# Tail of the second attention layer: more tiles finished singly, and the last tile split by columns across matmul, normalisation and output DMA

A Trainium2 kernel in raw Bass, reviewed for correctness before it was run.

## The reference

~~~python
import numpy as np
import jax
import jax.numpy as jnp
def _softmax(x, axis=-1):
    return jax.nn.softmax(x, axis=axis)
def _gelu(x):
    return jax.nn.gelu(x, approximate=True)
def _silu(x):
    return jax.nn.silu(x)
def _sigmoid(x):
    return jax.nn.sigmoid(x)
def _layernorm(x, axis=-1, eps=1e-05):
    m = jnp.mean(x, axis=axis, keepdims=True)
    v = jnp.var(x, axis=axis, keepdims=True)
    return (x - m) / jnp.sqrt(v + eps)
def _scatter_add(tgt, idx, src, axis=0):
    return tgt.at[idx].add(src)
def _segment_sum(src, seg, n):
    return jax.ops.segment_sum(src, seg, n)
kernel_name = 'mk_gnn_resnorm_d2_gnn_r8_e07649'
def setup_inputs(seed: int=0):
    np.random.seed(seed)
    _w = jnp.asarray
    def _rec_inputs():
        import jax
        import jax.numpy as jnp
        _gk = jax.random.key(seed)
        x = -0.0001126 + 1 * jax.random.normal(jax.random.fold_in(_gk, 1), (1250, 768), jnp.float32)
        _s = jax.random.randint(jax.random.fold_in(_gk, 2), (20000,), 0, 1250, jnp.int32)
        _d = jax.random.randint(jax.random.fold_in(_gk, 3), (20000,), 0, 1250, jnp.int32)
        _loop = jnp.arange(1250, dtype=jnp.int32)
        src = jnp.concatenate([_s, _d, _loop])
        dst = jnp.concatenate([_d, _s, _loop])
        _o = jnp.argsort(dst, stable=True)
        src = src[_o]
        dst = dst[_o]
        return (x, src, dst)
    x, src, dst = _rec_inputs()
    def _L0_gnn_setup():
        import jax, jax.numpy as jnp
        import numpy as np
        N_NODES = 1250
        N_EDGES = 12500
        DIM = 768
        key = jax.random.key(seed)
        k1, k2, k3, k4 = jax.random.split(key, 4)
        x = jax.random.normal(k1, (N_NODES, DIM), dtype=jnp.float32)
        edge_index = jax.random.randint(k2, (2, N_EDGES), 0, N_NODES, dtype=jnp.int32)
        W = jax.random.normal(k3, (DIM, DIM), dtype=jnp.float32) / np.sqrt(DIM)
        b = jnp.zeros((DIM,), dtype=jnp.float32)
        return {'x': x, 'edge_index': edge_index, 'W': W, 'b': b}
    _L0_gnn_all = _L0_gnn_setup()
    _L0_gnn_in = {k: v for k, v in _L0_gnn_all.items() if k in ('W', 'b')}
    del _L0_gnn_all
    def _L1_gnn_setup():
        import jax, jax.numpy as jnp
        import numpy as np
        N_NODES = 2500
        N_EDGES = 20000
        IN_DIM = 768
        HID = 256
        HEADS = 4
        OUT_DIM = 768
        LN_EPS = 1e-05
        def _add_self_loops(edge_index, n):
            loop = jnp.arange(n, dtype=edge_index.dtype)
            return jnp.concatenate([edge_index, jnp.stack([loop, loop])], axis=1)
        def gat_conv(x, edge_index, W, a_src, a_dst, bias, heads, out_ch, concat):
            n = x.shape[0]
            ei = _add_self_loops(edge_index, n)
            src, dst = (ei[0], ei[1])
            xl = (x @ W).reshape(n, heads, out_ch)
            alpha_src = jnp.einsum('nhc,hc->nh', xl, a_src)
            alpha_dst = jnp.einsum('nhc,hc->nh', xl, a_dst)
            e = jax.nn.leaky_relu(alpha_src[src] + alpha_dst[dst], 0.2)
            m = jax.ops.segment_max(e, dst, num_segments=n)
            e = jnp.exp(e - m[dst])
            s = jax.ops.segment_sum(e, dst, num_segments=n)
            alpha = e / (s[dst] + 1e-16)
            msg = xl[src] * alpha[:, :, None]
            out = jax.ops.segment_sum(msg, dst, num_segments=n)
            out = out.reshape(n, heads * out_ch) if concat else out.mean(axis=1)
            return out + bias
        def layer_norm(x, g, b):
            mu = jnp.mean(x, axis=-1, keepdims=True)
            var = jnp.var(x, axis=-1, keepdims=True)
            return (x - mu) * jax.lax.rsqrt(var + LN_EPS) * g + b
        key = jax.random.key(seed)
        ks = jax.random.split(key, 16)
        s = 0.02
        HC = HID * HEADS
        return {'x': jax.random.normal(ks[0], (N_NODES, IN_DIM), jnp.float32), 'edge_index': jax.random.randint(ks[1], (2, N_EDGES), 0, N_NODES, jnp.int64 if jax.config.jax_enable_x64 else jnp.int32), 'W1': jax.random.normal(ks[2], (IN_DIM, HC), jnp.float32) * s, 'a_src1': jax.random.normal(ks[3], (HEADS, HID), jnp.float32) * s, 'a_dst1': jax.random.normal(ks[4], (HEADS, HID), jnp.float32) * s, 'b1': jnp.zeros((HC,), jnp.float32), 'g1': jnp.ones((HC,), jnp.float32), 'be1': jnp.zeros((HC,), jnp.float32), 'Wr1': jax.random.normal(ks[5], (IN_DIM, HC), jnp.float32) * s, 'br1': jnp.zeros((HC,), jnp.float32), 'W2': jax.random.normal(ks[6], (HC, OUT_DIM), jnp.float32) * s, 'a_src2': jax.random.normal(ks[7], (1, OUT_DIM), jnp.float32) * s, 'a_dst2': jax.random.normal(ks[8], (1, OUT_DIM), jnp.float32) * s, 'b2': jnp.zeros((OUT_DIM,), jnp.float32), 'g2': jnp.ones((OUT_DIM,), jnp.float32), 'be2': jnp.zeros((OUT_DIM,), jnp.float32), 'Wr2': jax.random.normal(ks[9], (HC, OUT_DIM), jnp.float32) * s, 'br2': jnp.zeros((OUT_DIM,), jnp.float32)}
    _L1_gnn_all = _L1_gnn_setup()
    _L1_gnn_in = {k: v for k, v in _L1_gnn_all.items() if k in ('W1', 'a_src1', 'a_dst1', 'b1', 'g1', 'be1', 'Wr1', 'br1', 'W2', 'a_src2', 'a_dst2', 'b2', 'g2', 'be2', 'Wr2', 'br2')}
    del _L1_gnn_all
    return {'x': x, 'src': src, 'dst': dst, 'L0_gnn_W': _L0_gnn_in['W'], 'L0_gnn_b': _L0_gnn_in['b'], 'L1_gnn_W1': _L1_gnn_in['W1'], 'L1_gnn_a_src1': _L1_gnn_in['a_src1'], 'L1_gnn_a_dst1': _L1_gnn_in['a_dst1'], 'L1_gnn_b1': _L1_gnn_in['b1'], 'L1_gnn_g1': _L1_gnn_in['g1'], 'L1_gnn_be1': _L1_gnn_in['be1'], 'L1_gnn_Wr1': _L1_gnn_in['Wr1'], 'L1_gnn_br1': _L1_gnn_in['br1'], 'L1_gnn_W2': _L1_gnn_in['W2'], 'L1_gnn_a_src2': _L1_gnn_in['a_src2'], 'L1_gnn_a_dst2': _L1_gnn_in['a_dst2'], 'L1_gnn_b2': _L1_gnn_in['b2'], 'L1_gnn_g2': _L1_gnn_in['g2'], 'L1_gnn_be2': _L1_gnn_in['be2'], 'L1_gnn_Wr2': _L1_gnn_in['Wr2'], 'L1_gnn_br2': _L1_gnn_in['br2']}
def reference(x, src, dst, L0_gnn_W, L0_gnn_b, L1_gnn_W1, L1_gnn_a_src1, L1_gnn_a_dst1, L1_gnn_b1, L1_gnn_g1, L1_gnn_be1, L1_gnn_Wr1, L1_gnn_br1, L1_gnn_W2, L1_gnn_a_src2, L1_gnn_a_dst2, L1_gnn_b2, L1_gnn_g2, L1_gnn_be2, L1_gnn_Wr2, L1_gnn_br2):
    import jax
    import jax.numpy as jnp
    def _L0_gnn_ref(x, edge_index, W, b):
        import jax, jax.numpy as jnp
        import numpy as np
        N_NODES = 1250
        N_EDGES = 12500
        DIM = 768
        n = x.shape[0]
        loop = jnp.arange(n, dtype=edge_index.dtype)
        src = jnp.concatenate([edge_index[0], loop])
        dst = jnp.concatenate([edge_index[1], loop])
        deg = jax.ops.segment_sum(jnp.ones_like(dst, dtype=x.dtype), dst, num_segments=n)
        deg_inv_sqrt = jnp.where(deg > 0, jax.lax.rsqrt(deg), 0.0)
        norm = deg_inv_sqrt[src] * deg_inv_sqrt[dst]
        h = x @ W
        msg = h[src] * norm[:, None]
        out = jax.ops.segment_sum(msg, dst, num_segments=n)
        return out + b
    def _L1_gnn_ref(x, edge_index, W1, a_src1, a_dst1, b1, g1, be1, Wr1, br1, W2, a_src2, a_dst2, b2, g2, be2, Wr2, br2):
        import jax, jax.numpy as jnp
        import numpy as np
        N_NODES = 2500
        N_EDGES = 20000
        IN_DIM = 768
        HID = 256
        HEADS = 4
        OUT_DIM = 768
        LN_EPS = 1e-05
        def _add_self_loops(edge_index, n):
            loop = jnp.arange(n, dtype=edge_index.dtype)
            return jnp.concatenate([edge_index, jnp.stack([loop, loop])], axis=1)
        def gat_conv(x, edge_index, W, a_src, a_dst, bias, heads, out_ch, concat):
            n = x.shape[0]
            ei = _add_self_loops(edge_index, n)
            src, dst = (ei[0], ei[1])
            xl = (x @ W).reshape(n, heads, out_ch)
            alpha_src = jnp.einsum('nhc,hc->nh', xl, a_src)
            alpha_dst = jnp.einsum('nhc,hc->nh', xl, a_dst)
            e = jax.nn.leaky_relu(alpha_src[src] + alpha_dst[dst], 0.2)
            m = jax.ops.segment_max(e, dst, num_segments=n)
            e = jnp.exp(e - m[dst])
            s = jax.ops.segment_sum(e, dst, num_segments=n)
            alpha = e / (s[dst] + 1e-16)
            msg = xl[src] * alpha[:, :, None]
            out = jax.ops.segment_sum(msg, dst, num_segments=n)
            out = out.reshape(n, heads * out_ch) if concat else out.mean(axis=1)
            return out + bias
        def layer_norm(x, g, b):
            mu = jnp.mean(x, axis=-1, keepdims=True)
            var = jnp.var(x, axis=-1, keepdims=True)
            return (x - mu) * jax.lax.rsqrt(var + LN_EPS) * g + b
        h0 = x
        h = gat_conv(x, edge_index, W1, a_src1, a_dst1, b1, HEADS, HID, True)
        h = layer_norm(h, g1, be1)
        h = jax.nn.relu(h)
        h = h + (h0 @ Wr1 + br1)
        h1 = h
        h = gat_conv(h, edge_index, W2, a_src2, a_dst2, b2, 1, OUT_DIM, False)
        h = layer_norm(h, g2, be2)
        h = h + (h1 @ Wr2 + br2)
        return h
    edge_index = jnp.stack([src, dst])
    x = _layernorm(x + _L0_gnn_ref(x, edge_index, L0_gnn_W, L0_gnn_b), axis=-1)
    x = _layernorm(x + _L1_gnn_ref(x, edge_index, L1_gnn_W1, L1_gnn_a_src1, L1_gnn_a_dst1, L1_gnn_b1, L1_gnn_g1, L1_gnn_be1, L1_gnn_Wr1, L1_gnn_br1, L1_gnn_W2, L1_gnn_a_src2, L1_gnn_a_dst2, L1_gnn_b2, L1_gnn_g2, L1_gnn_be2, L1_gnn_Wr2, L1_gnn_br2), axis=-1)
    return x
_drawn_inputs = setup_inputs
def setup_inputs(seed=0):
    import zlib
    import numpy as np
    out = dict(_drawn_inputs(seed))
    spreads = {'L0_gnn_b': (0.0, 0.1),
     'L1_gnn_b1': (0.0, 0.1),
     'L1_gnn_g1': (1.0, 0.2),
     'L1_gnn_be1': (0.0, 0.1),
     'L1_gnn_br1': (0.0, 0.1),
     'L1_gnn_b2': (0.0, 0.1),
     'L1_gnn_g2': (1.0, 0.2),
     'L1_gnn_be2': (0.0, 0.1),
     'L1_gnn_br2': (0.0, 0.1)}
    factors = {'L1_gnn_a_dst1': 6.031, 'L1_gnn_a_src2': 3.175, 'L1_gnn_a_dst2': 6.371}
    for name, (base, spread) in spreads.items():
        noise = np.random.default_rng([zlib.crc32(name.encode()), seed]).standard_normal(out[name].shape)
        drawn = base * np.exp(spread * noise) if base else spread * noise
        out[name] = jnp.asarray(drawn.astype(out[name].dtype))
    for name, factor in factors.items():
        out[name] = (out[name] * factor).astype(out[name].dtype)
    return out
~~~

## The kernel before

This version passed the check below.

Parts that the change does not touch are left out, as marked.

~~~python
from contextlib import ExitStack
import concourse.bass as bass
from concourse import mybir
P = 128
N = 1250
T = -(-N // P)
NP = T * P
LAST = N - (T - 1) * P
E = 41250
ET = -(-E // P)
D = 768
KD = D // P
H, HID = 4, 256
HC = H * HID
KH = HC // P
HS = HID + 2
XS = D + 2
WSCALE = 64.0
LN_EPS = 1e-5
SOFTMAX_EPS = 1e-16
SLOPE = 0.2
NEG_BIG = -3e38
WD = 32
NB = NP // WD
SUBS = P // WD
G = 10
GP = G // 2
ETP = -(-ET // G) * G
IOTAS = 8
TAIL = 3
G_SHIFT = 18
G_INVERSE = -(-2 ** G_SHIFT // G)
EG = -(-ET // P)
KS = 2 * NP
PAD_DST = 2000
RANGE_BIG = 1024.0
F16_EXACT = 2048
C1 = 5
W1C = C1 * P
PSLOTS = 5
ESLOTS = 3
EVICT_AT = 3
LN_AT, LN_STEP = 5, 7
TR_AFTER, LOW_AFTER = 3, 10
W2_AT = (17, 18, 19, 27, 28, 29, 30, 38)
WR1_AT = {5: (0,), 6: (1, 2), 7: (3,), 8: (4, 5)}
C2 = 2
W2C = C1 * P
HALVES = T // C1
E2SLOTS, F2SLOTS = 4, 2
AHEAD = 2
R2_AFTER = {0: 3, 4: 4, 7: 5, 10: 6, 13: 7, 16: 8, 19: 9}
KB = 1024
def gnn_program(nc, x, src, dst, W0, b0, W1, a_src1, a_dst1, b1, g1, be1, Wr1, br1,
                W2, a_src2, a_dst2, b2, g2, be2, Wr2, br2, out):
    dt = mybir.dt
    f32, f16, bf16, i32, i16, u16 = dt.float32, dt.float16, dt.bfloat16, dt.int32, dt.int16, dt.uint16
    ALU, AX, ACT = mybir.AluOpType, mybir.AxisListType, mybir.ActivationFunctionType
    ds = bass.ds
    bytes_of = {f32: 4, i32: 4, f16: 2, bf16: 2, i16: 2, u16: 2}
    with ExitStack() as ctx:
        def sem(name):
            return ctx.enter_context(nc.semaphore(name))
        ARENA = 207 * KB
        arena = ctx.enter_context(nc.sbuf_tensor("arena", [P, ARENA // 4], f32))
        psum = ctx.enter_context(nc.psum_tensor("psum", [P, 8 * 512], f32))
        def at(byte, shape, dtype, parts=P):
            n = 1
            for s in shape:
                n *= s
            size = n * bytes_of[dtype]
            assert byte % 4 == 0 and byte + size <= ARENA, (byte, shape)
            v = arena[0:parts, byte // 4:byte // 4 + -(-size // 4)]
# ... lines 74 to 84 left out
            v = at(pos, shape, dtype, parts)
            n = 1
            for s in shape:
                n *= s
            pos += -(-n * bytes_of[dtype] // 4) * 4
            return v
        ident = small([P], f32)
        ident_w = small([P + P - WD], f16)
        ident_h = ident_w[:, P - WD:]
        ones_h = small([2], f16)
        half = small([T], f32)
        flag_i = small([1], i32)
        over = small([1], f32)
        ones_f = small([1], f32)
        deg = small([T], f32)
        deg_hi = small([T], f32)
        dinv = small([T], f32)
        stats = small([2, 6], f32)
        mv = small([2], f32)
        veps = small([1], f32)
        rstd = small([1], f32)
        stats2 = small([C2, 2 * 6], f32)
        mv2 = small([C2, 2], f32)
        veps2 = small([C2], f32)
        rstd2 = small([C2], f32)
        late_pos = pos
        asd_w = small([8, T], f32)
        asd = small([8, T], f32)
        as_s = small([4, T], f32)
        mx = small([4, T], f32)
        zz = small([4, T], f32)
        mm = small([4, T], f32)
        uv = small([8, T], f32)
        ssum = small([C1], f32)
        rsum = small([C1], f32)
        range_i = small([2 * NB], i32, 1)
        n_groups = small([NB], i32, 1)
        thr = small([2], f32, NB)
        span = small([2], f32, NB)
        endm1 = small([1], f32, NB)
        tmm = small([2, EG], f32)
        rows_sb = small([P], f32, 80)
        assert pos <= 4 * KB, pos
        par_rows = at(4 * KB, [4, HC], f32)
        CT = at(20 * KB, [T, NP], u16)
# ... lines 130 to 234 left out
        x1_d = nc.dram_tensor("x1_scratch", [T, P, D], f32).ap()
        r1_d = nc.dram_tensor("r1_scratch", [T, P, HC], f32).ap()
        r2_d = nc.dram_tensor("r2_scratch", [T, P, D], f32).ap()
        neg_d = nc.dram_tensor("neg_scratch", [P, T * NP], bf16).ap()
        as_d = nc.dram_tensor("as_scratch", [8 * NP], f32).ap()
        uv_d = nc.dram_tensor("uv_scratch", [8 * NP], f32).ap()
        def everywhere(row):
            return row.rearrange("(a n) -> a n", a=1).to_broadcast([P, row.shape[0]])
        S = {n: sem(n) for n in """
# ... lines 244 to 277 left out
        W_ROWS = [(W0, KD), (W1, KD), (Wr1, KD), (W2, KH), (Wr2, KH)]
        W_FIRST = [sum(k for _, k in W_ROWS[:i]) for i in range(5)]
        W_STAGE = [wst0, wst1, wstr1, wst2, wstr2]
        W_PARTS = [[[hi[:, k, :] for k in range(kn)], [lo[:, k, :] for k in range(kn)]]
# ... lines 282 to 284 left out
        def _(sp):
            full = ET - 1
            sp.wait_ge(S["pads"], 2)
            for a, b in ((src, src_i), (dst, dst_i)):
                sp.dma_start(b[:, 0:2, :], a[0:2 * P * P].rearrange("(g p e) -> p g e", g=2, p=P)).then_inc(S["edges"], 16)
                sp.dma_start(b[0:full - 2 * P, 2, :], a[2 * P * P:full * P].rearrange("(p e) -> p e", e=P)).then_inc(S["edges"], 16)
                sp.dma_start(b[full - 2 * P:full - 2 * P + 1, 2, 0:E - full * P],
                             a[full * P:E].rearrange("(p e) -> p e", p=1)).then_inc(S["edges"], 16)
            def weights(i, ks=None):
                for k in ks if ks is not None else range(W_ROWS[i][1]):
                    q = W_FIRST[i] + k
# ... lines 296 to 301 left out
            for t in range(T):
# ... lines 303 to 306 left out
                else:
                    sp.wait_ge(S["pads"], 3)
                    sp.dma_start(x_sb[0:LAST, t, :], x[t * P:N, :]).then_inc(S[f"x_in{t}"], 16)
            sp.wait_ge(S["h_done"], T)
            weights(1)
# ... lines 312 to 319 left out
            def rows(c, h):
                sp.wait_ge(S["uv_free"], c * H + h + 1)
                for part in range(2):
                    sp.dma_start(uv_row[h % 2][part],
                                 everywhere(uv_d[(part * H + h) * NP + c * W1C:(part * H + h) * NP + (c + 1) * W1C])).then_inc(S[f"uvr{h % 2}"], 16)
            for t in range(T):
                if t == T - 1:
# ... lines 327 to 365 left out
            sp.wait_ge(S["xl2_done"], T)
            for t in range(T):
                sp.dma_start(neg2[t], neg_d[:, t * NP:(t + 1) * NP]).then_inc(S[f"neg_in{t}"], 16)
            sp.wait_ge(S["as2_ok"], 1)
            for name, row, slot in (("par_br2", br2, 3), ("par_be2", be2, 2)):
                sp.dma_start(par_rows[:, slot, 0:D], everywhere(row)).then_inc(S[name], 16)
            for t in range(T):
                sp.wait_ge(S["r2_sb"], t + 1)
                sp.dma_start(r2_d[t], r2_st[t % 2]).then_inc(S[f"r2_out{t % 2}"], 16)
                if t + 2 < T:
                    sp.dma_start(xb_ld[t % 2], x1_d[t + 2]).then_inc(S[f"xb_in{t % 2}"], 16)
            sp.wait_ge(S["r2_out0"], 16 * (T // 2))
            sp.wait_ge(S["r2_out1"], 16 * (T // 2))
            sp.sem_inc(S["out_dma"], 16)
            for t in range(T):
                if t >= 2:
                    sp.wait_ge(S["r2_used"], t - 1)
                sp.dma_start(r2_ld[t % 2], r2_d[t]).then_inc(S[f"r2_in{t % 2}"], 16)
                if t >= 1:
                    sp.wait_ge(S["out_ok"], t)
                    sp.dma_start(out[(t - 1) * P:t * P, :], y3[(t - 1) % 2]).then_inc(S["out_dma"], 16)
            sp.wait_ge(S["out_ok"], T)
            sp.dma_start(out[(T - 1) * P:N, :], y3[(T - 1) % 2][0:LAST]).then_inc(S["out_dma"], 16)
            sp.wait_ge(S["out_dma"], 16 * (T + 1))
        @block.gpsimd
        def _(pool):
            pool.memset(src_i[:, 2, :], 0).then_inc(S["pads"], 1)
            pool.memset(dst_i[:, 2, :], PAD_DST).then_inc(S["pads"], 1)
            loose = dict(channel_multiplier=0, allow_small_or_imprecise_dtypes=True)
            pool.iota(key_io[:, 0].rearrange("p (k w) c -> p k w c", k=T), [[KS, T], [1, WD], [0, 2]], base=0,
                      channel_multiplier=0).then_inc(S["iotas"], 1)
            pool.iota(lo_io, [[1, P], [0, 2]], base=0, channel_multiplier=0).then_inc(S["iotas"], 1)
            for c in range(2):
                pool.iota(thr[:, c:c + 1], [[0, 1]], base=c * WD, channel_multiplier=WD,
                          allow_small_or_imprecise_dtypes=True).then_inc(S["iotas"], 1)
            pool.iota(t_io, [[1, EG * P]], base=0, **loose).then_inc(S["iotas"], 1)
            pool.memset(ident, 0.0).then_inc(S["ident_ok"], 1)
            pool.memset(ident_w, 0.0).then_inc(S["ident_ok"], 1)
            pool.wait_ge(S["ident_ok"], 2)
            for m, shift in ((ident, 0), (ident_w, P - WD)):
                pool.affine_select(out=m, in_=m, compare_op=ALU.not_equal, fill=1.0, base=shift,
                                   pattern=[[-1, P + shift]], channel_multiplier=1).then_inc(S["ident_ok"], 1)
            pool.memset(x_sb[:, T - 1, :], 0.0).then_inc(S["pads"], 1)
            pool.memset(zero_h, 0.0).then_inc(S["iotas"], 1)
# ... lines 410 to 412 left out
            def param(name, row, slot, n=HC):
                pool.dma_start(par_rows[:, slot, 0:n], everywhere(row)).then_inc(S[name], 16)
            flat = "h c -> (h c)"
            pool.wait_ge(S["blk_done"], NB)
# ... lines 417 to 440 left out
            for t in range(T):
                pool.wait_ge(S["r1_read"], t + 3)
                pool.tensor_tensor(r_st[t % 2], r_st[t % 2], par_rows[:, 3, :], ALU.add).then_inc(S["r1_sb"], 1)
                if t == 3:
                    for h in (2, 3):
# ... lines 446 to 448 left out
            param("par_be1", be1, 0)
            pool.wait_ge(S["r1_sb"], T)
            param("par_a2s", a_src2.rearrange(flat), 3, D)
            param("par_a2d", a_dst2.rearrange(flat), 2, D)
            pool.sem_inc(S["ln_rstd"], 1)
            for t in range(T):
                pool.wait_ge(S["ln_var"], t + 1)
                pool.wait_ge(S["ln_rstd"], t + 1)
                pool.tensor_tensor(rstd, veps, half[:, 0:1], ALU.pow).then_inc(S["ln_rstd"], 1)
                if t == C1 - 1:
                    pool.wait_ge(S["p_free"], 2 * H * T)
                    pool.wait_ge(S["w_lo"], W_FIRST[4])
                    pool.memset(xl2_hi[:, :, D:D + 2], 1.0).then_inc(S["xl2_ones"], 1)
            pool.wait_ge(S["h1_ok"], T)
            param("par_g2", g2, 1, D)
            param("par_b2", b2, 0, D)
            pool.sem_inc(S["ln2_rstd"], 1)
            def root(n, js):
                pool.wait_ge(S["ln2_var"], n + 1)
                pool.wait_ge(S["ln2_rstd"], n + 1)
                pool.tensor_tensor(rstd2[:, js], veps2[:, js], half[:, js], ALU.pow).then_inc(S["ln2_rstd"], 1)
            with pool.Fori(0, T // C2 - 1) as c:
                root(c * 2, slice(0, C2))
                root(c * 2 + 1, slice(0, C2))
            for j in range(C2):
                for m in range(2):
                    root(2 * (T // C2 - 1) + 2 * j + m, slice(j, j + 1))
        @block.tensor
        def _(pe):
            pe.wait_ge(S["ident_ok"], 4)
            pe.wait_ge(S["keys_prep"], 4)
            for g in range(EG):
                pe.transpose(p_key[:, g * P:(g + 1) * P], key_f[:, g, :], ident)
                last = pe.transpose(p_lo3[:, g * P:(g + 1) * P], lo_f[:, g, :], ident)
            last.then_inc(S["keys_tr"], 1)
            for g in range(EG):
                for m, o in enumerate((p_min, p_max)):
                    last = pe.matmul(o[:, g * P:(g + 1) * P], tmm[:, m, g:g + 1].to_broadcast([P, NB]), ident,
                                     start=True, stop=True)
            last.then_inc(S["tile_rows"], 1)
            def transposes(t):
                pe.wait_ge(S[f"x_in{t}"], 16)
                if t >= 2:
                    pe.wait_ge(S["h_read"], t - 1)
                else:
                    pe.wait_ge(S["ident_ok"], 4)
                for k in range(KD):
                    last = pe.transpose(p_out[t % 2][:, k * P:(k + 1) * P], x_sb[:, t, k * P:(k + 1) * P], ident)
                last.then_inc(S["x_tr"], 1)
            transposes(0)
            transposes(1)
            pe.wait_ge(S["ranges_f"], 1)
            for c in range(2):
                last = pe.matmul(p_rng[:, c * NB:(c + 1) * NB], span[:, c:c + 1], ident[0:NB, 0:NB], start=True, stop=True)
            last.then_inc(S["ranges_t"], 1)
            def product(o, lhs, rhs, t, kn, width, ks=None):
                for k in ks or range(kn):
                    for n, part in enumerate(lhs):
# ... lines 507 to 512 left out
            def project_nodes(t, ks):
# ... lines 514 to 517 left out
                if KD - 1 in ks:
                    last.then_inc(S["h_done"], 1)
            rounds = pe.alloc_register("pe_rounds")
            counts = [pe.alloc_register(f"pe_groups{i}") for i in range(2)]
            def count_block(b):
# ... lines 523 to 528 left out
                with pe.Fori(0, end):
                    pe.wait_ge(S[f"keys_ready{slot}"], counts[slot])
                    for i in range(G):
                        last = pe.matmul(p_c[slot], ring_lo[slot][:, i // 2, :, i % 2], ring_key[slot][:, i // 2, :, i % 2],
                                         start=False, stop=False)
                    last.then_inc(S[f"keys_free{slot}"], 1)
                    pe.reg_add(counts[slot], counts[slot], 1)
                t, row = b // SUBS, b % SUBS * WD
                pe.matmul(p_c[slot][:, t * WD:(t + 1) * WD], ident_w[0:WD, P - WD - row:2 * P - WD - row], ident_h[0:WD, 0:WD],
                          start=False, stop=True).then_inc(S["blk_done"], 1)
            def degrees(t):
                for n, made in ((0, "blk_free"), (1, "clo_ok")):
                    pe.wait_ge(S[made], t + 1 if n else (t + 1) * SUBS)
                    for k in range(T):
                        c = c_lo[:, t, k, :] if n else c_hi[:, k, t * P:(t + 1) * P]
                        last = pe.matmul(p_deg[:, n * T + t:n * T + t + 1], c, ones_h[:, 0:1], start=(k == 0), stop=(k == T - 1))
                last.then_inc(S["deg_done"], 1)
            project_nodes(0, range(KD))
            pe.wait_ge(S["ranges_i"], 1)
# ... lines 548 to 587 left out
            def masks():
                pe.wait_ge(S["gcn_read"], T + 2)
                for t in range(T):
                    if t >= 2:
                        pe.wait_ge(S["neg_ok"], t - 1)
                    for k in range(T):
                        last = pe.transpose(p_neg[t % 2][:, k * P:(k + 1) * P], c_hi[:, k, t * P:(t + 1) * P], ident_h)
                    last.then_inc(S["neg_tr"], 1)
                pe.wait_ge(S["neg_ok"], T)
            pe.wait_ge(S["gcn_read"], T + 1)
            pe.sem_inc(S["x1t_lo_ok"], 2)
            pe.sem_inc(S["xl_read"], 2)
            for what, t in X1_ORDER:
                if what == "tr":
                    pe.wait_ge(S["x1_ok"], t + 1)
                    pe.wait_ge(S["x1t_lo_ok"], t + 1)
                    for k in range(KD):
                        last = pe.transpose(p_tr[t % 2][:, k * P:(k + 1) * P], x1_sb[:, t, k * P:(k + 1) * P], ident)
                    last.then_inc(S["x1_tr"], 1)
                    if t == 1:
                        masks()
# ... lines 609 to 644 left out
            def h1_transposes(t):
# ... lines 646 to 648 left out
                for k in range(KH):
                    last = pe.transpose(p_h[:, k * P:(k + 1) * P], att[t][:, k * P:(k + 1) * P], ident)
                last.then_inc(S["h1_tr"], 1)
            def attend1(n):
                ch, k = n // T, n % T
                pe.wait_ge(S["pf_ok"], n + 1)
                for j in range(C1):
                    if k == 0 and ch:
                        pe.wait_ge(S["att_read"], (ch - 1) * C1 + j + 1)
                    last = pe.matmul(p_att[:, j, 0:HID + 1], pf[n % PSLOTS][:, j * P:(j + 1) * P],
                                     xl[ch % H][:, k, 0:HID + 1], start=(k == 0), stop=(k == T - 1))
                last.then_inc(S["p_free"], 1)
            for n in range(H * T):
                attend1(n)
# ... lines 663 to 677 left out
            for t in range(T):
# ... lines 679 to 683 left out
                if t == 0:
                    pe.wait_ge(S["as2_ok"], 1)
                    rows_of(asd[:, 0, :], range(8), p_as2[0])
                    rows_of(asd[:, 0, :], range(8, T), p_as2[1]).then_inc(S["as2_rows"], 1)
                elif t in (3, 4):
                    half = t - 3
                    pe.wait_ge(S["uv2_ok"], 1)
                    if half:
                        pe.wait_ge(S["uvr2"], 2)
                    for part in range(2):
                        last = rows_of(uv[:, part, :], range(half * C1, (half + 1) * C1), p_row2[part])
                    last.then_inc(S["uv2_rows"], 1)
                product2(p_x[t % 2], t, W_PARTS[4], range(KH // 2, KH)).then_inc(S["r2_done"], 1)
            pe.wait_ge(S["xl2_ones"], 1)
            pe.wait_ge(S["uvr2"], 2 * HALVES)
            for t in range(T):
                c, j = t // C2, t % C2
                if t in (1, 2):
                    pe.wait_ge(S["r2_sb"], T - 2 + t)
                if c >= 2:
                    pe.wait_ge(S["att2_read"], c - 1)
                for k in range(T):
                    n = t // C1 * T + k
                    if t % C1 == 0:
                        pe.wait_ge(S["pl2_ok"], n + 1)
                    for m, (p, xl2, w) in enumerate(((pp_hi, xl2_hi, D + 1), (pp_hi, xl2_lo, D), (pp_lo, xl2_hi, D + 1))):
                        for a, b in ((0, 512), (512, w)):
                            last = pe.matmul(p_att2[c % 2][:, j, a:b], p[n][:, t % C1 * P:(t % C1 + 1) * P], xl2[:, k, a:b],
                                             start=(k == 0 and m == 0), stop=(k == T - 1 and m == 2))
                last.then_inc(S["att2_done"], 1)
        @block.scalar
        def _(act):
            def cast(out_, in_, signal, scale=1.0):
                act.activation(out_, in_, ACT.Copy, scale=scale).then_inc(signal, 1)
            def weights(i, ks=None):
                for k in ks if ks is not None else range(W_ROWS[i][1]):
                    q = W_FIRST[i] + k
                    act.wait_ge(S[f"w_in{q % 6}"], 16 * (q // 6 + 1))
                    cast(W_PARTS[i][0][k], W_STAGE[i][k % len(W_STAGE[i])], S["w_hi"], WSCALE)
            def xt_high(t):
                act.wait_ge(S["x_tr"], t + 1)
                cast(xt_hi[:, :, t * P:(t + 1) * P], p_out[t % 2].rearrange("p (k n) -> p k n", k=KD), S["xt_hi_ok"])
            xt_high(0)
            xt_high(1)
            weights(0)
            for t in range(T):
                act.wait_ge(S["h_done"], t + 1)
                cast(h_sb[:, t, :], p_out[t % 2], S["h_read"], 1 / WSCALE)
                for j in range(SUBS):
                    b = t * SUBS + j
                    act.wait_ge(S["blk_done"], b + 1)
# ... lines 735 to 766 left out
            def evict(ch):
                act.wait_ge(S["rsum_ok"], ch + 1)
                for j in range(C1):
                    act.activation(att[ch // H * C1 + j][:, ch % H * HID:(ch % H + 1) * HID], p_att[:, j, 0:HID], ACT.Copy,
                                   scale=rsum[:, j:j + 1]).then_inc(S["att_read"], 1)
            def exps(n):
                ch, k, s = n // T, n % T, n % ESLOTS
# ... lines 774 to 808 left out
            def exps2(n):
# ... lines 810 to 812 left out
                if n >= E2SLOTS:
                    act.wait_ge(S["pl2_ok"], n - E2SLOTS + 1)
                if n >= F2SLOTS:
                    act.wait_ge(S["g2_ok"], n - F2SLOTS + 1)
# ... lines 817 to 835 left out
        def _(dve):
            steps_done, enter_loop, leave_loop = step_count()
            def weights(i, ks=None):
                for k in ks if ks is not None else range(W_ROWS[i][1]):
                    q = W_FIRST[i] + k
                    dve.wait_ge(S[f"w_in{q % 6}"], 16 * (q // 6 + 1))
                    dve.wait_ge(S["w_hi"], q + 1)
                    dve.scalar_tensor_tensor(W_PARTS[i][1][k], W_STAGE[i][k % len(W_STAGE[i])], WSCALE, W_PARTS[i][0][k],
                                             ALU.mult, ALU.subtract).then_inc(S["w_lo"], 1)
            dve.wait_ge(S["edges"], 96)
            dve.tensor_copy(dst_f, dst_i).then_inc(S["dve"], 1)
            dve.wait_ge(S["dve"], steps_done(1))
            dve.tensor_scalar(hi_i, src_i, 7, None, ALU.arith_shift_right).then_inc(S["dve"], 1)
            dve.wait_ge(S["dve"], steps_done(1))
            dve.tensor_scalar(lo_i, src_i, P - 1, None, ALU.bitwise_and).then_inc(S["dve"], 1)
            dve.wait_ge(S["dve"], steps_done(1))
            dve.scalar_tensor_tensor(key_f, hi_i, float(KS), dst_f, ALU.mult, ALU.add).then_inc(S["keys_prep"], 1)
            dve.tensor_copy(lo_f, lo_i).then_inc(S["keys_prep"], 1)
            dve.tensor_reduce(tmm[:, 0, :], dst_f, axis=AX.X, op=ALU.min).then_inc(S["keys_prep"], 1)
            dve.tensor_reduce(tmm[:, 1, :], dst_f, axis=AX.X, op=ALU.max).then_inc(S["keys_prep"], 1)
            dve.wait_ge(S["iotas"], 1)
            for j in range(1, SUBS):
                dve.tensor_scalar(key_io[:, j], key_io[:, 0], float(j * WD), None, ALU.add).then_inc(S["dve"], 1)
            dve.wait_ge(S["keys_tr"], 1)
            for shift in range(2):
# ... lines 861 to 864 left out
            dve.wait_ge(S["iotas"], IOTAS)
            dve.tensor_scalar(r_a, p_max, thr[:, 0:1], None, ALU.is_ge).then_inc(S["dve"], 1)
            dve.wait_ge(S["dve"], steps_done(1))
            dve.scalar_tensor_tensor(r_b, p_min, thr[:, 1:2], r_a, ALU.is_lt, ALU.mult).then_inc(S["dve"], 1)
            dve.wait_ge(S["dve"], steps_done(1))
            dve.scalar_tensor_tensor(r_c, r_b, -RANGE_BIG, t_io, ALU.mult, ALU.add).then_inc(S["dve"], 1)
            dve.wait_ge(S["dve"], steps_done(1))
            dve.scalar_tensor_tensor(r_d, t_io, 1.0, r_b, ALU.add, ALU.mult).then_inc(S["dve"], 1)
            dve.wait_ge(S["dve"], steps_done(1))
            dve.tensor_reduce(span[:, 0:1], r_c, axis=AX.X, op=ALU.min).then_inc(S["dve"], 1)
            dve.wait_ge(S["dve"], steps_done(1))
            dve.tensor_reduce(span[:, 1:2], r_d, axis=AX.X, op=ALU.max).then_inc(S["dve"], 1)
            dve.wait_ge(S["dve"], steps_done(1))
            dve.tensor_scalar(span[:, 0:1], span[:, 0:1], RANGE_BIG, None, ALU.add).then_inc(S["dve"], 1)
            dve.wait_ge(S["dve"], steps_done(1))
            dve.tensor_scalar(span[:, 1:2], span[:, 1:2], 1.0, None, ALU.max).then_inc(S["dve"], 1)
            dve.wait_ge(S["dve"], steps_done(1))
            dve.tensor_scalar(endm1, span[:, 1:2], -1.0, None, ALU.add).then_inc(S["dve"], 1)
            dve.wait_ge(S["dve"], steps_done(1))
            dve.tensor_tensor(span[:, 0:1], span[:, 0:1], endm1, ALU.min).then_inc(S["ranges_f"], 1)
# ... lines 885 to 1012 left out
            for what, t in X1_ORDER:
# ... lines 1014 to 1019 left out
                else:
# ... lines 1021 to 1024 left out
                    for i, pair in enumerate(xl_pairs):
                        cols = slice(2 * i * HID, 2 * (i + 1) * HID)
                        ins = dve.scalar_tensor_tensor(pair[:, :, t, 0:HID], p_x[t % 2][:, cols].rearrange("p (h n) -> p h n", h=2), 1 / WSCALE,
                                                       par_rows[:, 2, cols].rearrange("p (h n) -> p h n", h=2), ALU.mult, ALU.add)
                    ins.then_inc(S["xl_read"], 1)
                    weights(2, WR1_AT.get(t, ()))
            dve.wait_ge(S["dve"], steps_done())
            dve.tensor_scalar(asd, asd_w, 1 / WSCALE, None, ALU.mult).then_inc(S["as_ok"], 1)
            dve.wait_ge(S["as_ok"], 1)
            dve.tensor_scalar(as_s, asd[:, 0:H, :], SLOPE, None, ALU.mult).then_inc(S["dve"], 1)
            dve.wait_ge(S["dve"], steps_done(1))
            dve.wait_ge(S["as_tr"], 1)
# ... lines 1037 to 1049 left out
            def shifts(heads, signal):
                ad, z, m = asd[:, heads:2 * heads, :], zz[:, 0:heads, :], mm[:, 0:heads, :]
                dve.tensor_tensor(z, mx[:, 0:heads, :], ad, ALU.add).then_inc(S["dve"], 1)
                dve.wait_ge(S["dve"], steps_done(1))
                dve.scalar_tensor_tensor(m, z, SLOPE, z, ALU.mult, ALU.max).then_inc(S["dve"], 1)
                dve.wait_ge(S["dve"], steps_done(1))
                dve.tensor_tensor(uv[:, 0:heads, :], ad, m, ALU.subtract).then_inc(S["dve"], 1)
                dve.wait_ge(S["dve"], steps_done(1))
                dve.scalar_tensor_tensor(uv[:, heads:2 * heads, :], ad, SLOPE, m, ALU.mult, ALU.subtract).then_inc(signal, 1)
            shifts(H, S["uv_ok"])
            dve.wait_ge(S["uv_tr"], 1)
            dve.wait_ge(S["as_dram"], 16)
            dve.tensor_copy(rows_sb, p_rows).then_inc(S["uv_rows"], 1)
            def xl2_low(t):
# ... lines 1064 to 1068 left out
                dve.scalar_tensor_tensor(xl2_lo[:, t, 0:D], p_x[t % 2][:, 0:D], 1 / WSCALE, xl2_hi[:, t, 0:D],
                                         ALU.mult, ALU.subtract).then_inc(S["xl2_lo_ok"], 1)
            def sums(ch):
                dve.wait_ge(S["p_free"], (ch + 1) * T)
                dve.tensor_scalar(ssum, p_att[:, :, HID:HID + 1].rearrange("p j n -> p (j n)"), SOFTMAX_EPS, None, ALU.add).then_inc(S["dve"], 1)
                dve.wait_ge(S["dve"], steps_done(1))
                if ch:
                    dve.wait_ge(S["att_read"], ch * C1)
                dve.reciprocal(rsum, ssum).then_inc(S["rsum_ok"], 1)
            def make_weights(n):
                ch, k, s = n // T, n % T, n % ESLOTS
# ... lines 1080 to 1091 left out
            def norm_start(t):
                y = att[t]
                dve.wait_ge(S["att_read"], (t // C1 * H + H - 1) * C1 + t % C1 + 1)
                moments(y, HC, S["ln_var"])
                dve.scalar_tensor_tensor(y, y, mv[:, 0:1], par_rows[:, 1, :], ALU.subtract, ALU.mult).then_inc(S["dve"], 1)
                steps_done(1)
            def norm_end(t):
                y = att[t]
                dve.wait_ge(S["ln_rstd"], t + 2)
                dve.wait_ge(S["dve"], steps_done())
                dve.scalar_tensor_tensor(y, y, rstd, par_rows[:, 0, :], ALU.mult, ALU.add).then_inc(S["dve"], 1)
                dve.wait_ge(S["dve"], steps_done(1))
                dve.wait_ge(S[f"r_in{t % 2}"], (t // 2 + 1) * 16)
                dve.scalar_tensor_tensor(y, y, 0.0, r_ld[t % 2], ALU.max, ALU.add).then_inc(S["h1_ok"], 1)
            def h1_low(t):
                dve.wait_ge(S["h1t_hi_ok"], t + 1)
                dve.tensor_tensor(h1t_lo[t], p_h.rearrange("p (k n) -> p k n", k=KH), h1t_hi[t], ALU.subtract).then_inc(S["h1t_lo_ok"], 1)
            for n in range(H * T):
                make_weights(n)
# ... lines 1111 to 1136 left out
            dve.wait_ge(S["dve"], steps_done())
            dve.tensor_scalar(asd[:, 0:2, :], asd_w[:, 0:2, :], 1 / WSCALE, None, ALU.mult).then_inc(S["as2_ok"], 1)
            dve.wait_ge(S["as2_ok"], 1)
            dve.tensor_scalar(as_s[:, 0, :], asd[:, 0, :], SLOPE, None, ALU.mult).then_inc(S["dve"], 1)
            dve.wait_ge(S["dve"], steps_done(1))
            dve.wait_ge(S["asr2"], 2)
            def max2(first, end):
                for i in range(first, end):
                    dve.wait_ge(S[f"neg_in{i}"], 16)
                    max_as(as2_row, 0, i, junk2[i % 2], neg2[i])
            def xb_sum(t):
                dve.wait_ge(S[f"xb_in{t % 2}"], 16 * (t // 2 + 1))
                dve.tensor_tensor(xb_ld[t % 2], xb_ld[t % 2], par_rows[:, 3, 0:D], ALU.add).then_inc(S["dve"], 1)
                dve.wait_ge(S["dve"], steps_done(1))
            def r2_evict(t):
# ... lines 1152 to 1154 left out
                dve.scalar_tensor_tensor(r2_st[t % 2], p_x[t % 2][:, 0:D], 1 / WSCALE, xb_ld[t % 2],
                                         ALU.mult, ALU.add).then_inc(S["r2_sb"], 1)
            max2(0, 4)
            dve.wait_ge(S["par_br2"], 16)
            dve.wait_ge(S["par_be2"], 16)
            dve.tensor_tensor(par_rows[:, 3, 0:D], par_rows[:, 3, 0:D], par_rows[:, 2, 0:D], ALU.add).then_inc(S["dve"], 1)
            dve.wait_ge(S["dve"], steps_done(1))
            xb_sum(0)
# ... lines 1163 to 1170 left out
            r2_evict(2)
            xb_sum(3)
            def low2(n):
                dve.wait_ge(S["ph2_ok"], n + 1)
                dve.tensor_tensor(pp_lo[n], ee1[n % E2SLOTS], pp_hi[n], ALU.subtract).then_inc(S["pl2_ok"], 1)
            for n in range(HALVES * T):
                half, k, e = n // T, n % T, ee1[n % E2SLOTS]
                dve.wait_ge(S["ex2_ok"], n * 2 + 2)
                dve.tensor_tensor(e, e, ee2[n % F2SLOTS], ALU.max).then_inc(S["g2_ok"], 1)
                if n >= 2:
                    low2(n - 2)
                dve.wait_ge(S["g2_ok"], n + 1)
                dve.scalar_tensor_tensor(e, e, 1.0, CT[:, k, half * W2C:(half + 1) * W2C], ALU.min, ALU.mult).then_inc(S["pf2_ok"], 1)
                if n in R2_AFTER:
                    r2_evict(R2_AFTER[n])
                    if R2_AFTER[n] + 1 < T:
                        xb_sum(R2_AFTER[n] + 1)
            low2(HALVES * T - 2)
            low2(HALVES * T - 1)
            dve.wait_ge(S["par_b2"], 16)
            dve.wait_ge(S["par_g2"], 16)
            def moments2(js):
                for j in js:
                    for m in range(2):
                        ins = dve.bn_stats(stats2[:, j, m * 6:(m + 1) * 6], y2[j][:, m * D // 2:(m + 1) * D // 2])
                ins.then_inc(S["dve"], 1)
                dve.wait_ge(S["dve"], steps_done(1))
                for j in js:
                    ins = dve.bn_aggr(mv2[:, j, :], stats2[:, j, :])
                ins.then_inc(S["dve"], 1)
                dve.wait_ge(S["dve"], steps_done(1))
                dve.tensor_scalar(veps2[:, js[0]:js[-1] + 1], mv2[:, js[0]:js[-1] + 1, 1:2].rearrange("p j a -> p (j a)"), LN_EPS, None,
                                  ALU.add).then_inc(S["ln2_var"], 1)
            def finish(c, js, n):
                first, end = js[0], js[-1] + 1
                acc = p_att2[c % 2]
                dve.wait_ge(S["att2_done"], c * C2 + end)
                dve.tensor_scalar(ssum[:, first:end], acc[:, first:end, D:D + 1].rearrange("p j n -> p (j n)"), SOFTMAX_EPS, None, ALU.add).then_inc(S["dve"], 1)
                dve.wait_ge(S["dve"], steps_done(1))
                dve.reciprocal(rsum[:, first:end], ssum[:, first:end]).then_inc(S["dve"], 1)
                dve.wait_ge(S["dve"], steps_done(1))
                for j in js:
                    ins = dve.scalar_tensor_tensor(y2[j], acc[:, j, 0:D], rsum[:, j:j + 1], par_rows[:, 0, 0:D], ALU.mult, ALU.add)
                ins.then_inc(S["att2_read"], 1)
                dve.wait_ge(S["att2_read"], c + 1 + (first if len(js) == 1 else 0))
                moments2(js)
                for j in js:
                    ins = dve.scalar_tensor_tensor(y2[j], y2[j], mv2[:, j, 0:1], par_rows[:, 1, 0:D], ALU.subtract, ALU.mult)
                ins.then_inc(S["dve"], 1)
                dve.wait_ge(S["ln2_rstd"], n + 2)
                dve.wait_ge(S["dve"], steps_done(1))
                for j in js:
                    dve.wait_ge(S[f"r2_in{j}"], (c + 1) * 16)
                    dve.scalar_tensor_tensor(y2[j], y2[j], rstd2[:, j:j + 1], r2_ld[j], ALU.mult, ALU.add).then_inc(S["r2_used"], 1)
                dve.wait_ge(S["r2_used"], c * C2 + end)
                moments2(js)
                dve.wait_ge(S["ln2_rstd"], n + 3)
                dve.wait_ge(S["out_dma"], (c * C2 + 1) * 16)
                for j in js:
                    dve.tensor_scalar(y3[j], y2[j], mv2[:, j, 0:1], rstd2[:, j:j + 1], ALU.subtract, ALU.mult).then_inc(S["out_ok"], 1)
            for c in range(T // C2 - 1):
                finish(c, range(C2), c * 2)
            for j in range(C2):
                finish(T // C2 - 1, [j], 2 * (T // C2 - 1) + 2 * j)
_INS = ["x", "src", "dst", "L0_gnn_W", "L0_gnn_b", "L1_gnn_W1", "L1_gnn_a_src1", "L1_gnn_a_dst1", "L1_gnn_b1",
        "L1_gnn_g1", "L1_gnn_be1", "L1_gnn_Wr1", "L1_gnn_br1", "L1_gnn_W2", "L1_gnn_a_src2", "L1_gnn_a_dst2",
        "L1_gnn_b2", "L1_gnn_g2", "L1_gnn_be2", "L1_gnn_Wr2", "L1_gnn_br2"]
def kernel(**inputs):
    import numpy as _np
    import concourse.bacc as _bacc
    from concourse import mybir as _mybir
    from concourse.bass_utils import run_bass_kernel_spmd as _run
    nc = _bacc.Bacc("TRN2", target_bir_lowering=False, num_devices=1)
    arrays, args = {}, []
    for name in _INS:
        a = _np.ascontiguousarray(inputs[name])
        arrays[f"in_{name}_dram"] = a
        args.append(nc.dram_tensor(f"in_{name}_dram", a.shape, _mybir.dt.from_np(a.dtype), kind="ExternalInput").ap())
    out = nc.dram_tensor("out_dram", (N, D), _mybir.dt.float32, kind="ExternalOutput").ap()
    gnn_program(nc, *args, out)
    r = _run(nc, [arrays], core_ids=[0])
    return r.results[0]["out_dram"]
~~~

## The change

The change shortens the end of the kernel, where PE has finished and only the last normalisation chain remains. Three pairs of row tiles are still finished two at a time, and the last four tiles are finished one by one so that DVE stays close behind PE. For the very last tile, PE computes columns 512 to 768 with the softmax sum first, so DVE can evacuate and take statistics on them while PE computes columns 0 to 512. The last result is written and sent out in two column halves, so the first DMA overlaps the second half's computation.

~~~diff
--- before.py
+++ after.py
@@ -48,8 +48,9 @@
 W2C = C1 * P
 HALVES = T // C1
 E2SLOTS, F2SLOTS = 4, 2
 AHEAD = 2
+PAIRS = 3
 R2_AFTER = {0: 3, 4: 4, 7: 5, 10: 6, 13: 7, 16: 8, 19: 9}
 KB = 1024
 def gnn_program(nc, x, src, dst, W0, b0, W1, a_src1, a_dst1, b1, g1, be1, Wr1, br1,
                 W2, a_src2, a_dst2, b2, g2, be2, Wr2, br2, out):
@@ -102,9 +103,9 @@
         stats = small([2, 6], f32)
         mv = small([2], f32)
         veps = small([1], f32)
         rstd = small([1], f32)
-        stats2 = small([C2, 2 * 6], f32)
+        stats2 = small([C2, 3 * 6], f32)
         mv2 = small([C2, 2], f32)
         veps2 = small([C2], f32)
         rstd2 = small([C2], f32)
         late_pos = pos
@@ -383,10 +384,12 @@
                 sp.dma_start(r2_ld[t % 2], r2_d[t]).then_inc(S[f"r2_in{t % 2}"], 16)
                 if t >= 1:
                     sp.wait_ge(S["out_ok"], t)
                     sp.dma_start(out[(t - 1) * P:t * P, :], y3[(t - 1) % 2]).then_inc(S["out_dma"], 16)
-            sp.wait_ge(S["out_ok"], T)
-            sp.dma_start(out[(T - 1) * P:N, :], y3[(T - 1) % 2][0:LAST]).then_inc(S["out_dma"], 16)
+            for m in range(2):
+                cols = slice(m * D // 2, (m + 1) * D // 2)
+                sp.wait_ge(S["out_ok"], T + m)
+                sp.dma_start(out[(T - 1) * P:N, cols], y3[(T - 1) % 2][0:LAST, cols]).then_inc(S["out_dma"], 16)
             sp.wait_ge(S["out_dma"], 16 * (T + 1))
         @block.gpsimd
         def _(pool):
             pool.memset(src_i[:, 2, :], 0).then_inc(S["pads"], 1)
@@ -466,14 +469,14 @@
             def root(n, js):
                 pool.wait_ge(S["ln2_var"], n + 1)
                 pool.wait_ge(S["ln2_rstd"], n + 1)
                 pool.tensor_tensor(rstd2[:, js], veps2[:, js], half[:, js], ALU.pow).then_inc(S["ln2_rstd"], 1)
-            with pool.Fori(0, T // C2 - 1) as c:
+            with pool.Fori(0, PAIRS) as c:
                 root(c * 2, slice(0, C2))
                 root(c * 2 + 1, slice(0, C2))
-            for j in range(C2):
+            for i in range(T - PAIRS * C2):
                 for m in range(2):
-                    root(2 * (T // C2 - 1) + 2 * j + m, slice(j, j + 1))
+                    root(2 * PAIRS + 2 * i + m, slice(i % C2, i % C2 + 1))
         @block.tensor
         def _(pe):
             pe.wait_ge(S["ident_ok"], 4)
             pe.wait_ge(S["keys_prep"], 4)
@@ -701,17 +704,19 @@
                 if t in (1, 2):
                     pe.wait_ge(S["r2_sb"], T - 2 + t)
                 if c >= 2:
                     pe.wait_ge(S["att2_read"], c - 1)
-                for k in range(T):
-                    n = t // C1 * T + k
-                    if t % C1 == 0:
-                        pe.wait_ge(S["pl2_ok"], n + 1)
-                    for m, (p, xl2, w) in enumerate(((pp_hi, xl2_hi, D + 1), (pp_hi, xl2_lo, D), (pp_lo, xl2_hi, D + 1))):
-                        for a, b in ((0, 512), (512, w)):
-                            last = pe.matmul(p_att2[c % 2][:, j, a:b], p[n][:, t % C1 * P:(t % C1 + 1) * P], xl2[:, k, a:b],
-                                             start=(k == 0 and m == 0), stop=(k == T - 1 and m == 2))
-                last.then_inc(S["att2_done"], 1)
+                for part in (((512, D), (0, 512)) if t == T - 1 else (None,)):
+                    for k in range(T):
+                        n = t // C1 * T + k
+                        if t % C1 == 0:
+                            pe.wait_ge(S["pl2_ok"], n + 1)
+                        for m, (p, xl2, ones) in enumerate(((pp_hi, xl2_hi, 1), (pp_hi, xl2_lo, 0), (pp_lo, xl2_hi, 1))):
+                            for a, b in ((part,) if part else ((0, 512), (512, D))):
+                                b += ones if b == D else 0
+                                last = pe.matmul(p_att2[c % 2][:, j, a:b], p[n][:, t % C1 * P:(t % C1 + 1) * P], xl2[:, k, a:b],
+                                                 start=(k == 0 and m == 0), stop=(k == T - 1 and m == 2))
+                    last.then_inc(S["att2_done"], 1)
         @block.scalar
         def _(act):
             def cast(out_, in_, signal, scale=1.0):
                 act.activation(out_, in_, ACT.Copy, scale=scale).then_inc(signal, 1)
@@ -1188,51 +1193,77 @@
             low2(HALVES * T - 2)
             low2(HALVES * T - 1)
             dve.wait_ge(S["par_b2"], 16)
             dve.wait_ge(S["par_g2"], 16)
-            def moments2(js):
+            LAST_CUTS = (0, 512, D)
+            def spread(j, part, ends):
+                for m in part:
+                    ins = dve.bn_stats(stats2[:, j, m * 6:(m + 1) * 6], y2[j][:, ends[m]:ends[m + 1]])
+                return ins
+            def moments2(js, pieces):
                 for j in js:
-                    for m in range(2):
-                        ins = dve.bn_stats(stats2[:, j, m * 6:(m + 1) * 6], y2[j][:, m * D // 2:(m + 1) * D // 2])
-                ins.then_inc(S["dve"], 1)
-                dve.wait_ge(S["dve"], steps_done(1))
-                for j in js:
-                    ins = dve.bn_aggr(mv2[:, j, :], stats2[:, j, :])
+                    ins = dve.bn_aggr(mv2[:, j, :], stats2[:, j, 0:6 * pieces])
                 ins.then_inc(S["dve"], 1)
                 dve.wait_ge(S["dve"], steps_done(1))
                 dve.tensor_scalar(veps2[:, js[0]:js[-1] + 1], mv2[:, js[0]:js[-1] + 1, 1:2].rearrange("p j a -> p (j a)"), LN_EPS, None,
                                   ALU.add).then_inc(S["ln2_var"], 1)
-            def finish(c, js, n):
-                first, end = js[0], js[-1] + 1
+            HALF_CUTS = (0, D // 2, D)
+            def finish(first, end, n, read):
+                js = [t % C2 for t in range(first, end)]
+                c, a, b = first // C2, js[0], js[-1] + 1
                 acc = p_att2[c % 2]
-                dve.wait_ge(S["att2_done"], c * C2 + end)
-                dve.tensor_scalar(ssum[:, first:end], acc[:, first:end, D:D + 1].rearrange("p j n -> p (j n)"), SOFTMAX_EPS, None, ALU.add).then_inc(S["dve"], 1)
-                dve.wait_ge(S["dve"], steps_done(1))
-                dve.reciprocal(rsum[:, first:end], ssum[:, first:end]).then_inc(S["dve"], 1)
-                dve.wait_ge(S["dve"], steps_done(1))
-                for j in js:
-                    ins = dve.scalar_tensor_tensor(y2[j], acc[:, j, 0:D], rsum[:, j:j + 1], par_rows[:, 0, 0:D], ALU.mult, ALU.add)
-                ins.then_inc(S["att2_read"], 1)
-                dve.wait_ge(S["att2_read"], c + 1 + (first if len(js) == 1 else 0))
-                moments2(js)
+                dve.wait_ge(S["att2_done"], end)
+                dve.tensor_scalar(ssum[:, a:b], acc[:, a:b, D:D + 1].rearrange("p j n -> p (j n)"), SOFTMAX_EPS, None, ALU.add).then_inc(S["dve"], 1)
+                dve.wait_ge(S["dve"], steps_done(1))
+                dve.reciprocal(rsum[:, a:b], ssum[:, a:b]).then_inc(S["dve"], 1)
+                dve.wait_ge(S["dve"], steps_done(1))
+                if end < T:
+                    for j in js:
+                        ins = dve.scalar_tensor_tensor(y2[j], acc[:, j, 0:D], rsum[:, j:j + 1], par_rows[:, 0, 0:D], ALU.mult, ALU.add)
+                    ins.then_inc(S["att2_read"], 1)
+                    dve.wait_ge(S["att2_read"], read)
+                    for j in js:
+                        ins = spread(j, (0, 1), HALF_CUTS)
+                else:
+                    j, left, right = js[0], slice(0, 512), slice(512, D)
+                    dve.scalar_tensor_tensor(y2[j][:, right], acc[:, j, right], rsum[:, j:j + 1], par_rows[:, 0, right],
+                                             ALU.mult, ALU.add).then_inc(S["att2_read"], 1)
+                    dve.wait_ge(S["att2_read"], read)
+                    spread(j, (1,), LAST_CUTS)
+                    dve.wait_ge(S["att2_done"], end + 1)
+                    dve.scalar_tensor_tensor(y2[j][:, left], acc[:, j, left], rsum[:, j:j + 1], par_rows[:, 0, left],
+                                             ALU.mult, ALU.add).then_inc(S["att2_read"], 1)
+                    dve.wait_ge(S["att2_read"], read + 1)
+                    ins = spread(j, (0,), LAST_CUTS)
+                ins.then_inc(S["dve"], 1)
+                dve.wait_ge(S["dve"], steps_done(1))
+                moments2(js, 2)
                 for j in js:
                     ins = dve.scalar_tensor_tensor(y2[j], y2[j], mv2[:, j, 0:1], par_rows[:, 1, 0:D], ALU.subtract, ALU.mult)
                 ins.then_inc(S["dve"], 1)
                 dve.wait_ge(S["ln2_rstd"], n + 2)
                 dve.wait_ge(S["dve"], steps_done(1))
                 for j in js:
                     dve.wait_ge(S[f"r2_in{j}"], (c + 1) * 16)
                     dve.scalar_tensor_tensor(y2[j], y2[j], rstd2[:, j:j + 1], r2_ld[j], ALU.mult, ALU.add).then_inc(S["r2_used"], 1)
-                dve.wait_ge(S["r2_used"], c * C2 + end)
-                moments2(js)
+                dve.wait_ge(S["r2_used"], end)
+                for j in js:
+                    ins = spread(j, (0, 1), HALF_CUTS)
+                ins.then_inc(S["dve"], 1)
+                dve.wait_ge(S["dve"], steps_done(1))
+                moments2(js, 2)
                 dve.wait_ge(S["ln2_rstd"], n + 3)
                 dve.wait_ge(S["out_dma"], (c * C2 + 1) * 16)
                 for j in js:
-                    dve.tensor_scalar(y3[j], y2[j], mv2[:, j, 0:1], rstd2[:, j:j + 1], ALU.subtract, ALU.mult).then_inc(S["out_ok"], 1)
-            for c in range(T // C2 - 1):
-                finish(c, range(C2), c * 2)
-            for j in range(C2):
-                finish(T // C2 - 1, [j], 2 * (T // C2 - 1) + 2 * j)
+                    for m in range(2 if end == T else 1):
+                        cols = slice(m * D // 2, (m + 1) * D // 2) if end == T else slice(0, D)
+                        dve.tensor_scalar(y3[j][:, cols], y2[j][:, cols], mv2[:, j, 0:1], rstd2[:, j:j + 1],
+                                          ALU.subtract, ALU.mult).then_inc(S["out_ok"], 1)
+            for c in range(PAIRS):
+                finish(c * C2, (c + 1) * C2, c * 2, c + 1)
+            for i in range(T - PAIRS * C2):
+                t = PAIRS * C2 + i
+                finish(t, t + 1, 2 * PAIRS + 2 * i, PAIRS + 1 + i)
 _INS = ["x", "src", "dst", "L0_gnn_W", "L0_gnn_b", "L1_gnn_W1", "L1_gnn_a_src1", "L1_gnn_a_dst1", "L1_gnn_b1",
         "L1_gnn_g1", "L1_gnn_be1", "L1_gnn_Wr1", "L1_gnn_br1", "L1_gnn_W2", "L1_gnn_a_src2", "L1_gnn_a_dst2",
         "L1_gnn_b2", "L1_gnn_g2", "L1_gnn_be2", "L1_gnn_Wr2", "L1_gnn_br2"]
 def kernel(**inputs):
~~~

## The check

The check is the build for the chip, then a run in the instruction-level simulator with its race detector on. The run must end, and the outputs must be finite and agree with the reference within bounds. The ways it can end:

A. it passes
B. a data race: two accesses to the same memory (SBUF, PSUM or DRAM) that nothing orders, a PSUM bank conflict among them
C. a semaphore race: a wait that different increments can meet, or an increment or clear that is not ordered with a wait and can change what the wait sees
D. deadlock or hang: instructions wait on each other for ever, whether the build finds the cycle, the simulator stops, or the run times out
E. NaN or inf turns up in an output or on the way
F. wrong values: finite, but they differ from the reference by more than the check allows
G. a read of memory that was never written or still holds another tile's data, or an access out of bounds
H. the build refuses the kernel: no space, an operand or instruction that the hardware rules do not allow, or a check of the builder such as low-precision accumulation
I. the chip stops the program with an error

## The review, before the run

The fresh counts are worked through with T=10, C2=2, PAIRS=3.

**PE to DVE, `att2_done`.** Tiles 0 to 8 give one increment each and tile 9 gives two, so the total is 11. `finish` waits for `end` = 2, 4, 6, 7, 8, 9, 10, then `end + 1` = 11. Safe.

**DVE to PE, `att2_read`.** Pairs bring it to 1, 2, 3, and singles to 4, 5, 6. The last tile brings it to 7 and 8, matching `read` and `read + 1`. PE's `att2_read >= c - 1` asks for 2 before tiles 6 and 7, and 3 before tiles 8 and 9. Those values still mean that pairs 1 and 2 are evacuated. Safe.

**PSUM.** Each matmul slice (0:512 and 512:769) must sit in its own bank. While DVE reads column D and 512:768 of tile 9, PE writes the neighbouring bank. Tile 6 is read while tile 7 fills other banks. `start` is set once per bank in each `part` pass. `b += ones if b == D else 0` reproduces the old widths 769, 768, 769. Safe.

**Pool roots.** DVE raises `ln2_var` twice per `finish`: 6 for the pairs and 8 for the singles. Pool runs 3×2 and 4×2 roots with `n` = 6 to 13, and the slice `i % C2` equals `t % C2`. DVE's `n + 2` and `n + 3` match. Safe.

**DVE statistics.** `spread` plus `moments2` give two `dve` increments, each with its `steps_done(1)`. The right part is written, waited for through `att2_read`, then read by `bn_stats`. Cuts of 512 and 256 give unequal counts. `bn_aggr` should weight by the stored counts, so this is a small numeric doubt. A 512-column `bn_stats` matches half of the 1024-column first norm.

**Space.** `stats2` grows by 48 bytes. Assuming the hidden allocator starts at zero, the visible small tensors end at 4052 bytes, within the 4096 asserted.

**r2 loads.** Tile t's load waits for `r2_used >= t - 1`. DVE waits for `(c + 1) * 16` on the slot's own semaphore. Tile 6 needs no load that depends on its own output, so there is no cycle.

**y3 reuse.** Tiles 6 and 7 wait for `out_dma >= 112`, the initial 16 plus output DMAs 0 to 5. Tile 6 meets it before its own DMA can be issued. Tiles 8 and 9 wait for 144 in the same way. Safe.

**The end of SP is the least trustworthy place.** `out_ok` now reaches 11, and the waits `T + m` = 10 and 11 are right. However, tile 9 now issues two DMAs, each adding 16 to `out_dma`.

The total is 16 from `sp.sem_inc`, 9×16 for tiles 0 to 8, and 2×16 for tile 9, which makes 192 = 16·(T+2). The closing line is still `sp.wait_ge(S["out_dma"], 16 * (T + 1))`, which is 176. That was exact when the last tile had one DMA; it is now one DMA short.

DVE has waited for 144, so the last three DMAs (tile 8, and both halves of tile 9) can all be in flight. SP does not wait for any of them to complete between issuing them. Any two full completions, or a mixture of partial ones, reach 176.

The Trainium skill's DMA page says completion is not FIFO per issuing engine, and that two in-flight DMAs sharing a semaphore can fill each other's count. The wait therefore does not identify which DMAs landed, and one increment is unordered with it. The kernel may also end with a piece of `out` unwritten.

The rest of the kernel gives each in-flight load its own semaphore (`x_in{t}`, `neg_in{t}`, `r2_in{t % 2}`) or waits for the full total. In the simulator the data would probably still land correctly, so the race detector's semaphore rule is the likeliest first report. The remedy is `16 * (T + 2)`.

Chances: A 15%, B 6%, C 68%, D 2%, E 1%, F 5%, G 1%, H 2%, I 0%.

Forecast: C

## The result

The version failed with a semaphore race.

~~~text
SemaphoreRace: SP (I-9586) waits for semaphore $236 out_dma >= 176, which can be met by SP (I-339) (incremented it to 160), SP (I-341) (incremented it to 176) and also by SP (I-341) (incremented it to 176), SP (I-343) (incremented it to 192): on hardware the wait may pass after either.
~~~

## The repair

A later version passed the same check. Against the failing version:

~~~diff
--- before.py
+++ after.py
@@ -383,19 +383,19 @@
                     sp.wait_ge(S["r2_used"], t - 1)
                 sp.dma_start(r2_ld[t % 2], r2_d[t]).then_inc(S[f"r2_in{t % 2}"], 16)
                 if t >= 1:
                     sp.wait_ge(S["out_ok"], t)
                     sp.dma_start(out[(t - 1) * P:t * P, :], y3[(t - 1) % 2]).then_inc(S["out_dma"], 16)
             for m in range(2):
                 cols = slice(m * D // 2, (m + 1) * D // 2)
                 sp.wait_ge(S["out_ok"], T + m)
                 sp.dma_start(out[(T - 1) * P:N, cols], y3[(T - 1) % 2][0:LAST, cols]).then_inc(S["out_dma"], 16)
-            sp.wait_ge(S["out_dma"], 16 * (T + 1))
+            sp.wait_ge(S["out_dma"], 16 * (T + 2))
         @block.gpsimd
         def _(pool):
             pool.memset(src_i[:, 2, :], 0).then_inc(S["pads"], 1)
             pool.memset(dst_i[:, 2, :], PAD_DST).then_inc(S["pads"], 1)
             loose = dict(channel_multiplier=0, allow_small_or_imprecise_dtypes=True)
             pool.iota(key_io[:, 0].rearrange("p (k w) c -> p k w c", k=T), [[KS, T], [1, WD], [0, 2]], base=0,
                       channel_multiplier=0).then_inc(S["iotas"], 1)
             pool.iota(lo_io, [[1, P], [0, 2]], base=0, channel_multiplier=0).then_inc(S["iotas"], 1)
             for c in range(2):
~~~

## Why

**The fault.** The change splits the last output DMA in two and leaves the wait that closes the SP program at its old number. These lines now issue two DMAs:

`for m in range(2):`
`sp.dma_start(out[(T - 1) * P:N, cols], y3[(T - 1) % 2][0:LAST, cols]).then_inc(S["out_dma"], 16)`

The next line is unchanged context: `sp.wait_ge(S["out_dma"], 16 * (T + 1))`.

**The count, with T = 10.** `sp.sem_inc(S["out_dma"], 16)` brings the semaphore to 16. The DMA of tile k, for k from 0 to 8, brings it to 16·(k + 2), so tile 8 makes it 160. The first half of tile 9 makes 176 and the second half makes 192. These are the three values in the message, so by value I-339 is tile 8's output DMA, I-341 the first half of tile 9, and I-343 the second half.

**How many are in flight.** For tile 8, DVE passes `dve.wait_ge(S["out_dma"], (c * C2 + 1) * 16)` with c = 4, which is 144, before it raises `out_ok` to 9. SP issues tile 8's DMA only after that value. So everything up to tile 7 has landed by then.

SP then issues tile 8 and the two halves. Between them it waits only on `out_ok`, never for one of these DMAs to complete.

From 144 the closing wait needs 32 more, while 48 are on the way. Tile 8 and the first half meet it, and so do the two halves. Those are the two sets the tool prints. Tile 8 with the second half would also add up, as would partial completions. The message does not list these, and nothing shown says why.

**Before the change.** The old total was 16 + 10·16 = 176, exactly the number waited for. Tile 8 and tile 9 could both be in flight, but only both in full could reach it.

**The repair.** One line changes: `16 * (T + 1)` becomes `16 * (T + 2)`, which is 192. That is the whole total, so the wait cannot pass until every output DMA has posted its full increment, in whatever order they finish. This cures the fault, because the kernel's last wait again covers every write to `out`. It does not merely silence the checker. The repair shown has no other line, and the later version passed.

**What had nothing to do with it.** The repaired version keeps the column split on PE, the new `finish`, the Pool roots, the wider `stats2` and the two-step `out_ok`. They therefore needed no change to pass the check.

**What is not settled.** The report stops at the race, so it does not show whether the failing version's output values were right in the simulator.

## On a chip

Harm is possible: SP could pass its last wait while part of the last 98 rows, or of tile 8, is still unwritten, because the Trainium skill's DMA page says that DMAs in flight on a shared semaphore can fill each other's count and need not complete in issue order. By that page's rule a 98-row HWDGE transfer uses 14 engines and the sequencer posts the other 2 counts at once, so some of the count precedes any data. Nothing shown says whether the end of the program waits for outstanding DMAs anyway, and no chip run is shown.

## The review in hindsight

The review was right and named the exact line. The deciding step was adding up every increment of `out_dma` after the split: "The total is 16 from `sp.sem_inc`, 9×16 for tiles 0 to 8, and 2×16 for tile 9, which makes 192 = 16·(T+2)". It then set that against the untouched 176.

The second step was to find what is still unordered at that wait. It used DVE's wait for 144 to show that exactly three DMAs could be outstanding: "Any two full completions, or a mixture of partial ones, reach 176." The tool's two sets are cases of this.

It also chose the right letter, judging that the semaphore rule would report first. Its other judgement, that the data would probably land in the simulator, is not settled by the report. The remedy it gave, `16 * (T + 2)`, is the repair that passed.

The other counts it worked through are consistent with that pass, since the repair left those lines alone. These are the 11 increments of `att2_done`, the final 8 of `att2_read`, the 14 roots, and the 112 and 144 for `y3`. The run shows no real flaw.

## What to carry to other kernels

When a change splits one DMA into several, add up again all increments of its semaphore and compare the sum with every wait on it, including waits that the diff leaves untouched. Check that the number of a closing wait is the sum of all increments made to its semaphore up to that point; here, with three DMAs in flight, one DMA less let different sets of completions meet it. The order in which one engine issues DMAs does not help, because they need not complete in that order.
